# A change to a kernel

A Trainium2 kernel in Tile for eight cores. Each change is traced through the code before it is run; then its result is given, and at the end why.

## The inputs

From the reference program:

~~~python
kernel_name = 'mk_macaron_d2_jaxref_r8_038523'
~~~

The reference program's inputs, by name, type and shape, before any split over the cores:

~~~text
L0_attn_x: bfloat16 [16, 512, 128]
L0_attn_qkv_w: bfloat16 [128, 128]
L0_attn_temp: bfloat16 [16, 1]
L0_attn_out_w: bfloat16 [128, 128]
L0_attn_out_b: bfloat16 [128]
L0_ffn_W1: bfloat16 [4, 128, 512]
L0_ffn_b1: bfloat16 [4, 512]
L0_ffn_W2: bfloat16 [4, 512, 128]
L0_ffn_b2: bfloat16 [4, 128]
L0_ffn_Wg: bfloat16 [128, 4]
L0_ffn_bg: bfloat16 [4]
L1_attn_w_qkv: bfloat16 [128, 384]
L1_attn_w_proj: bfloat16 [128, 128]
L1_attn_b_proj: bfloat16 [128]
L1_ffn_expert_sel: bfloat16 [32, 128]
L1_ffn_keys: bfloat16 [32, 128, 64]
L1_ffn_values: bfloat16 [32, 64, 128]
~~~

## The kernel

This version passes the check below.

~~~python
import ml_dtypes
import numpy as np
from concourse import mybir
F32 = mybir.dt.float32
BF = mybir.dt.bfloat16
OP = mybir.AluOpType
ACT = mybir.ActivationFunctionType
AX = mybir.AxisListType
N = 512
T = 4
NB = 2
H = 16
HD = 8
OFFSET = 8.0
WARM = 14
SAFE = 60.0
CK = 400
def input_shard_spec():
    return {"L0_attn_x": (("core_a", "core_b", "hbm"), None, None)}
def _consts():
    c = np.arange(128)
    d = c % HD
    theta = 1.0 / 10000.0 ** (np.arange(0, HD, 2, dtype=np.float32) / HD) * 3.0
    ang = np.arange(N, dtype=np.float32)[None, :] * theta[d // 2][:, None].astype(np.float32)
    cos, sin = np.cos(ang), np.sin(ang)
    ident = np.eye(128)
    mean = np.full((128, 128), 1.0 / 128)
    ones = np.ones((128, 128))
    sel = (c[:, None] // HD == np.arange(H)[None, :]).astype(np.float32)
    return np.concatenate([ident, mean, ones, sel, cos, sin], axis=1).astype(ml_dtypes.bfloat16)
def kernel(tc, ins, outs):
    nc = tc.nc
    V, S, G, P = nc.vector, nc.scalar, nc.gpsimd, nc.tensor
    out = outs[0]
    ins = {k: v[tuple(slice(None) for _ in v.shape)] for k, v in ins.items()}
    carr = _consts()
    cdram = nc.inline_tensor(carr, name="mk_consts")
    from contextlib import ExitStack
    with ExitStack() as es:
        pool = lambda name, bufs, **k: es.enter_context(tc.tile_pool(name=name, bufs=bufs, **k))
        import concourse.bass as bass
        W = pool("w", 1)
        X = pool("x", 1)
        wk = pool("wk", 4)
        xw = pool("xw", 2)
        wk3 = pool("wk3", 5)
        big = pool("big", 3)
        hp = pool("hp", 4)
        pp = pool("pp", 6)
        dr = pool("dr", 2, space=bass.MemoryType.DRAM)
        psS = pool("psS", 2, space=bass.MemoryType.PSUM)
        psY = pool("psY", 2, space=bass.MemoryType.PSUM)
        psH = pool("psH", 2, space=bass.MemoryType.PSUM)
        xv = ins["L0_attn_x"]
        xb = [X.tile([128, T, 128], BF, name=f"xin{b}") for b in range(NB)]
        def ldx(b):
            nc.sync.dma_start(out=xb[b][:], in_=xv[b].rearrange("(t p) d -> p t d", p=128))
        ldx(0)
        cst = W.tile([128, CK], BF, name="cst")
        nc.scalar.dma_start(out=cst[:], in_=cdram[:, 0:CK])
        ident, cmean, ones = cst[:, 0:128], cst[:, 128:256], cst[:, 256:384]
        selm = cst[:, 384:400]
        wg = W.tile([128, 4], BF, name="wg")
        nc.sync.dma_start(out=wg[:], in_=ins["L0_ffn_Wg"])
        w1 = W.tile([128, 4, 512], BF, name="w1")
        w1v = ins["L0_ffn_W1"].rearrange("e d f -> d e f")
        nc.sync.dma_start(out=w1[:, 0:1, :], in_=w1v[:, 0:1, :])
        b1r = W.tile([16, 128], BF, name="b1r")
        nc.scalar.dma_start(out=b1r[:], in_=ins["L0_ffn_b1"].rearrange("e (c p) -> (e c) p", p=128))
        bg = W.tile([128, 4], BF, name="bg")
        nc.scalar.dma_start(out=bg[:], in_=ins["L0_ffn_bg"].partition_broadcast(128))
        ldx(1)
        nc.sync.dma_start(out=w1[:, 1:4, :], in_=w1v[:, 1:4, :])
        w2 = W.tile([128, 16, 128], BF, name="w2")
        w2v = ins["L0_ffn_W2"].rearrange("e (c p) d -> p (e c) d", p=128)
        nc.sync.dma_start(out=w2[:, 0:8, :], in_=w2v[:, 0:8, :])
        b2 = W.tile([128, 4, 128], BF, name="b2")
        nc.scalar.dma_start(out=b2[:], in_=ins["L0_ffn_b2"].partition_broadcast(128))
        nc.sync.dma_start(out=w2[:, 8:16, :], in_=w2v[:, 8:16, :])
        qkvo = W.tile([128, 2, 128], BF, name="qkvo")
        nc.sync.dma_start(out=qkvo[:, 0, :], in_=ins["L0_attn_qkv_w"])
        nc.sync.dma_start(out=qkvo[:, 1, :], in_=ins["L0_attn_out_w"])
        obb = W.tile([128, 2, 128], BF, name="obb")
        nc.sync.dma_start(out=obb[:, 0, :], in_=ins["L0_attn_out_b"].partition_broadcast(128))
        nc.sync.dma_start(out=obb[:, 1, :], in_=ins["L1_attn_b_proj"].partition_broadcast(128))
        temp = W.tile([128, 16], BF, name="temp")
        nc.sync.dma_start(out=temp[:], in_=ins["L0_attn_temp"].rearrange("h o -> (h o)").partition_broadcast(128))
        esel = W.tile([32, 128], BF, name="esel")
        nc.sync.dma_start(out=esel[:], in_=ins["L1_ffn_expert_sel"])
        keys = W.tile([128, 16, 2, 64], BF, name="keys")
        for h in range(2):
            nc.sync.dma_start(
                out=keys[:, :, h, :],
                in_=ins["L1_ffn_keys"][16 * h : 16 * h + 16].rearrange("c d f -> d c f"),
            )
        vals = W.tile([128, 16, 128], BF, name="vals")
        for h in range(2):
            nc.sync.dma_start(
                out=vals[64 * h : 64 * h + 64, :, :],
                in_=ins["L1_ffn_values"][16 * h : 16 * h + 16].rearrange("c f d -> f c d"),
            )
        wqkv = W.tile([128, 3, 128], BF, name="wqkv")
        nc.sync.dma_start(out=wqkv[:], in_=ins["L1_attn_w_qkv"].rearrange("c (s o) -> c s o", s=3))
        wproj = W.tile([128, 128], BF, name="wproj")
        nc.sync.dma_start(out=wproj[:], in_=ins["L1_attn_w_proj"])
        cs = W.tile([128, 2, N], BF, name="cs")
        nc.sync.dma_start(out=cs[:], in_=cdram[:, CK:].rearrange("p (s n) -> p s n", s=2))
        zeros = W.tile([128, 512], BF, name="zeros")
        G.memset(zeros[:], 0.0)
        mhalf = W.tile([128, T], F32, name="mhalf")
        G.memset(mhalf[:], -0.5)
        warm = W.tile([128, T], F32, name="warm")
        G.tensor_tensor(warm[:], mhalf[:], mhalf[:], OP.mult)
        G.tensor_tensor(warm[:], warm[:], mhalf[:], OP.pow)
        wps = psH.tile([128, 512], F32, name="h")
        for _ in range(WARM):
            P.matmul(wps[:], zeros[:, 0:128], zeros[:], start=True, stop=True)
        vaug = [X.tile([128, T, H, HD + 1], BF, name=f"vaug{b}") for b in range(NB)]
        wqr = W.tile([128, 2, 128], BF, name="wqr")
        wT = W.tile([128, 2, 128], BF, name="wT")
        eselT = W.tile([128, 32], BF, name="eselT")
        selt0 = W.tile([128, 16], F32, name="selt0")
        b1 = W.tile([128, 16], F32, name="b1")
        tp = psH.tile([128, 16], BF, name="h")
        P.transpose(tp[:], b1r[:], ident[0:16, 0:16])
        V.tensor_copy(b1[:], tp[:])
        def setup_a0():
            tp = psH.tile([128, 2, 128], BF, name="h")
            for i in range(2):
                P.transpose(tp[:, i, :], qkvo[:, i, :], ident)
            V.tensor_copy(wT[:], tp[:])
            V.tensor_tensor(selt0[:], selm, temp[:], OP.mult)
        self32 = W.tile([128, H], F32, name="self32")
        def setup_f1():
            G.tensor_copy(self32[:], selm)
            for t in vaug:
                G.memset(t[:, :, :, HD : HD + 1], 1.0)
            tp = psH.tile([128, 32], BF, name="h")
            P.transpose(tp[:], esel[:], ident[0:32, 0:32])
            V.tensor_copy(eselT[:], tp[:])
            for s in range(2):
                src = wqkv[:, s, :].rearrange("c (i two) -> c i two", two=2)
                dst = wqr[:, s, :].rearrange("c (i two) -> c i two", two=2)
                G.tensor_scalar(dst[:, :, 0:1], src[:, :, 1:2], -1.0, None, OP.mult)
                G.tensor_copy(dst[:, :, 1:2], src[:, :, 0:1])
        held = []
        def rel(i):
            if i is not None:
                held[i] = False
        xcur = list(xb)
        xf = [X.tile([128, T, 128], F32, name=f"xf{b}") for b in range(NB)]
        def layernorm(b, t0=0, nt=T, x=None):
            x = x or xcur[b]
            st = wk.tile([128, nt, 6], F32, name=f"st{nt}")
            mv = wk.tile([128, nt, 2], F32, name=f"mv{nt}")
            for t in range(nt):
                V.bn_stats(st[:, t, :], x[:, t0 + t, :])
                V.bn_aggr(mv[:, t, :], st[:, t, :])
            yield "V", 0.3 * nt, 0.2
            ve = wk.tile([128, nt], F32, name=f"ve{nt}")
            G.tensor_scalar(ve[:], mv[:, :, 1], 1e-5, None, OP.add)
            rs = wk.tile([128, nt], F32, name=f"rs{nt}")
            G.tensor_tensor(rs[:], ve[:], mhalf[:, 0:nt], OP.pow)
            yield "G", 0.3 + 0.25 * nt, 0.3
            xn = wk.tile([128, nt, 128], BF, name=f"xn{nt}")
            for t in range(nt):
                V.tensor_scalar(xn[:, t, :], x[:, t0 + t, :], mv[:, t, 0:1], rs[:, t : t + 1], OP.subtract, OP.mult)
            yield "V", 0.22 * nt, 0.2
            tp = psH.tile([128, nt, 128], BF, name="h")
            for t in range(nt):
                P.transpose(tp[:, t, :], xn[:, t, :], ident)
            xnT = wk3.tile([128, nt, 128], BF, name=f"xnT{nt}")
            V.tensor_copy(xnT[:], tp[:])
            yield "V", 0.2 + 0.07 * nt, 0.6
            return xnT
        def ffn0(b):
            xnT = yield from layernorm(b)
            x = xcur[b]
            xo = xf[b]
            hq = []
            def up(p):
                hps = psS.tile([128, 2, 512], F32, name="s")
                hT = hp.tile([128, 2, 512], BF, name="hT")
                for i in range(2):
                    c = 2 * p + i
                    P.matmul(hps[:, i, :], w1[:, c // 4, (c % 4) * 128 : (c % 4) * 128 + 128], xnT[:], start=True, stop=True)
                for i in range(2):
                    c = 2 * p + i
                    S.activation(hT[:, i, :], hps[:, i, :], ACT.Gelu, bias=b1[:, c : c + 1])
                hq.append(hT)
            up(0)
            lg = psH.tile([128, T, 4], F32, name="h")
            for t in range(T):
                P.matmul(lg[:, t, :], xnT[:, t, :], wg[:], start=True, stop=True)
            lgs = wk.tile([128, T, 4], F32, name="lgs")
            V.tensor_tensor(lgs[:], lg[:], bg[:].unsqueeze(1).broadcast_to([128, T, 4]), OP.add)
            mx = wk.tile([128, T], F32, name="mx")
            V.tensor_reduce(mx[:], lgs[:], AX.X, OP.max)
            oh = wk.tile([128, T, 4], F32, name="oh")
            V.tensor_tensor(oh[:], lgs[:], mx[:].unsqueeze(2).broadcast_to([128, T, 4]), OP.is_ge)
            V.tensor_scalar(oh[:], oh[:], 0.5, None, OP.mult)
            yield "S", 1.15, 0.3
            up(1)
            yield "S", 1.15, 0.3
            for e in range(4):
                ya = yield "acq"
                y = psY.tile([128, T, 128], F32, name="y")
                P.matmul(y[:], cmean, b2[:, e, :].unsqueeze(1).broadcast_to([128, T, 128]), start=True, stop=False,
                         skip_group_check=True)
                for half in range(2):
                    p = 2 * e + half
                    if p + 2 < 8:
                        up(p + 2)
                    hT = hq[p]
                    for i in range(2):
                        c = 2 * half + i
                        for t in range(T):
                            P.matmul(y[:, t, :], hT[:, i, t * 128 : (t + 1) * 128], w2[:, e * 4 + c, :],
                                     start=False, stop=(c == 3), skip_group_check=True)
                    yield "S", 1.15, 0
                src = x if e == 0 else xo
                for t in range(T):
                    V.scalar_tensor_tensor(xo[:, t, :], y[:, t, :], oh[:, t, e : e + 1], src[:, t, :], OP.mult, OP.add)
                rel(ya)
                yield "V", 1.0, 0
            xcur[b] = xo
        def attn0(b):
            xnT = yield from layernorm(b)
            x = xcur[b]
            G.tensor_tensor(x[:], x[:], obb[:, 0, :].unsqueeze(1).broadcast_to([128, T, 128]), OP.add)
            wTp = psS.tile([128, 512], F32, name="s")
            P.matmul(wTp[:], wT[:, 0, :], xnT[:], start=True, stop=True)
            ya = yield "acq"
            wtk = psY.tile([128, T, 128], F32, name="y")
            for t in range(T):
                P.matmul(wtk[:, t, :], xnT[:, t, :], wT[:, 0, :], start=True, stop=True)
            w2T = wk.tile([128, T, 128], BF, name="w2T")
            nrm = wk.tile([128, 1], F32, name="nrm")
            S.activation(w2T[:], wTp[:], ACT.Square, accum_out=nrm[:])
            w2k = wk.tile([128, T, 128], BF, name="w2k")
            S.activation(w2k[:], wtk[:], ACT.Square)
            inv = wk.tile([128, 1], F32, name="inv")
            V.tensor_scalar(inv[:], nrm[:], 1e-24, None, OP.max)
            V.reciprocal(inv[:], inv[:])
            selt = wk.tile([128, 16], BF, name="selt")
            V.tensor_scalar(selt[:], selt0[:], inv[:], None, OP.mult)
            yield "S", 1.2, 0.8
            sp = psH.tile([128, T, 16], F32, name="h")
            for t in range(T):
                P.matmul(sp[:, t, :], w2T[:, t, :], selt[:], start=True, stop=True)
            smx = wk.tile([128, T], F32, name="smx")
            V.tensor_reduce(smx[:], sp[:], AX.X, OP.max)
            sd = wk.tile([128, T, 16], F32, name="sd")
            V.tensor_tensor(sd[:], sp[:], smx[:].unsqueeze(2).broadcast_to([128, T, 16]), OP.subtract)
            th = wk.tile([128, T, 16], F32, name="th")
            S.activation(th[:], sd[:], ACT.Tanh, scale=0.5)
            nu = wk.tile([128, T, 16], F32, name="nu")
            V.tensor_scalar(nu[:], th[:], 1.0, None, OP.add)
            de = wk.tile([128, T, 16], F32, name="de")
            V.tensor_scalar(de[:], th[:], -1.0, 1.0, OP.mult, OP.add)
            V.reciprocal(de[:], de[:])
            V.tensor_tensor(nu[:], nu[:], de[:], OP.mult)
            sm = wk.tile([128, T], F32, name="sm")
            V.tensor_reduce(sm[:], nu[:], AX.X, OP.add)
            V.reciprocal(sm[:], sm[:])
            pi = wk.tile([128, T, 16], BF, name="pi")
            V.tensor_tensor(pi[:], nu[:], sm[:].unsqueeze(2).broadcast_to([128, T, 16]), OP.mult)
            yield "V", 2.5, 1.5
            dp = psH.tile([128, 2, 16], F32, name="h")
            for i in range(2):
                for t in range(T):
                    P.matmul(dp[:, i, :], w2k[:, t, :] if i == 0 else ones, pi[:, t, :], start=(t == 0), stop=(t == T - 1))
            dsel = wk.tile([128, 2], F32, name="dsel")
            junk = wk.tile([128, 2, 16], F32, name="junk")
            for i in range(2):
                V.scalar_tensor_tensor(junk[:, i, :], dp[:, i, :], 1.0, selm, OP.mult, OP.mult, accum_out=dsel[:, i : i + 1])
            att = wk.tile([128, 2], F32, name="att")
            V.tensor_scalar(att[:, 0:1], dsel[:, 1:2], 1e-8, None, OP.add)
            V.tensor_tensor(att[:, 1:2], att[:, 0:1], dsel[:, 0:1], OP.add)
            V.reciprocal(att[:, 1:2], att[:, 1:2])
            V.scalar_tensor_tensor(att[:, 0:1], att[:, 0:1], -1.0, att[:, 1:2], OP.mult, OP.mult)
            wo = wk.tile([128, 128], BF, name="wo")
            V.tensor_scalar(wo[:], wT[:, 1, :], att[:, 0:1], None, OP.mult)
            yield "V", 0.6, 0.5
            ot = wk.tile([128, T, 128], BF, name="ot")
            V.tensor_tensor(
                ot[:].rearrange("p t (h d) -> p (t h) d", d=HD),
                wtk[:].rearrange("p t (h d) -> p (t h) d", d=HD),
                pi[:].rearrange("p t h -> p (t h)").unsqueeze(2).broadcast_to([128, T * 16, HD]),
                OP.mult,
            )
            rel(ya)
            tp = psH.tile([128, T, 128], BF, name="h")
            for t in range(T):
                P.transpose(tp[:, t, :], ot[:, t, :], ident)
            oT = wk.tile([128, T, 128], BF, name="oT")
            V.tensor_copy(oT[:], tp[:])
            yield "V", 1.2, 1.0
            ya = yield "acq"
            y = psY.tile([128, T, 128], F32, name="y")
            for t in range(T):
                P.matmul(y[:, t, :], oT[:, t, :], wo[:], start=True, stop=True)
            V.tensor_tensor(x[:], y[:], x[:], OP.add)
            rel(ya)
            yield "V", 0.6, 0.6
        def ffn1(b, hf, final):
            t0 = 2 * hf
            x = xg[b] if final else xcur[b]
            xnT = yield from layernorm(b, t0, 2, x)
            lg = psH.tile([128, 2, 32], F32, name="h")
            for t in range(2):
                P.matmul(lg[:, t, :], xnT[:, t, :], eselT[:], start=True, stop=True)
            lgs = wk.tile([128, 2, 32], F32, name="lg1")
            V.tensor_copy(lgs[:], lg[:])
            th = wk.tile([128, 2, 32], F32, name="th1")
            S.activation(th[:], lg[:], ACT.Tanh, scale=0.5)
            m8 = wk.tile([128, 2, 8], F32, name="m8")
            for t in range(2):
                V.max(m8[:, t, :], lgs[:, t, :])
            V.tensor_scalar(th[:], th[:], 1.0, 0.25, OP.add, OP.mult)
            V.tensor_tensor(lgs[:], lgs[:], m8[:, :, 3:4].broadcast_to([128, 2, 32]), OP.is_ge)
            g = wk.tile([128, 2, 32], BF, name="g")
            V.tensor_tensor(g[:], th[:], lgs[:], OP.mult)
            yield "V", 0.7, 0.9
            gp = psH.tile([32, 2, 128], BF, name="h")
            for t in range(2):
                P.transpose(gp[:, t, :], g[:, t, :], ident)
            gT = wk.tile([32, 256], BF, name="gT")
            V.tensor_copy(gT[:], gp[:])
            gd = dr.tile([32, 256], BF, name="gd")
            nc.sync.dma_start(out=gd[:], in_=gT[:])
            gbc = big.tile([128, 16, 256], BF, name="gbc")
            for q in range(2):
                for h in range(2):
                    nc.sync.dma_start(
                        out=gbc[64 * h : 64 * h + 64, 8 * q : 8 * q + 8, :],
                        in_=gd[16 * h + 8 * q : 16 * h + 8 * q + 8, :].partition_broadcast(64),
                    )
            yield "V", 0.2, 6.0
            ya = yield "acq"
            y = psY.tile([128, 2, 128], F32, name="y")
            P.matmul(y[:], cmean, zeros[:, 0:256], start=True, stop=False, skip_group_check=True)
            for p in range(8):
                hps = psH.tile([128, 2, 256], F32, name="h")
                for i in range(2):
                    P.matmul(hps[:, i, :], keys[:, 2 * p + i, :, :], xnT[:], start=True, stop=True)
                hg = hp.tile([128, 2, 256], BF, name="hg")
                V.scalar_tensor_tensor(hg[:], hps[:], 0.0, gbc[:, 2 * p : 2 * p + 2, :], OP.max, OP.mult)
                for i in range(2):
                    for t in range(2):
                        P.matmul(y[:, t, :], hg[:, i, t * 128 : (t + 1) * 128], vals[:, 2 * p + i, :],
                                 start=False, stop=(p == 7 and i == 1), skip_group_check=True)
                yield "V", 0.62, 0
            dst = mine[:, b, t0 : t0 + 2, :] if final else x[:, t0 : t0 + 2, :]
            V.tensor_tensor(dst, y[:], x[:, t0 : t0 + 2, :], OP.add)
            rel(ya)
            yield "V", 0.35, 0.5
        qkm = X.tile([128, NB, 2, 2], F32, name="qkm")
        flag = X.tile([1, 1], mybir.dt.int32, name="flag")
        xg = [X.tile([128, T, 128], F32, name=f"xg{b}") for b in range(NB)]
        def guard():
            mq = wk.tile([128, NB, 2], F32, name="mq")
            V.tensor_reduce(mq[:], qkm[:], AX.X, OP.max)
            pr = wk.tile([128, NB], F32, name="pr")
            V.tensor_tensor(pr[:], mq[:, :, 0], mq[:, :, 1], OP.mult)
            bound = psH.tile([1, NB, H], F32, name="h")
            for b in range(NB):
                P.matmul(bound[:, b, :], pr[:, b : b + 1], self32[:], start=True, stop=True)
            bm = wk.tile([1, 1], F32, name="bm")
            V.tensor_reduce(bm[:], bound[:], AX.XY, OP.max)
            V.tensor_scalar(flag[:], bm[:], SAFE * float(HD) ** 0.5, None, OP.is_gt)
        qT = [X.tile([128, N], BF, name=f"qT{b}") for b in range(NB)]
        kh = [X.tile([128, H, N], BF, name=f"kh{b}") for b in range(NB)]
        def qkv1(b, hf):
            t0 = 2 * hf
            sl = slice(256 * hf, 256 * hf + 256)
            xnT = yield from layernorm(b, t0, 2)
            x = xcur[b]
            G.tensor_tensor(x[:, t0 : t0 + 2, :], x[:, t0 : t0 + 2, :],
                            obb[:, 1, :].unsqueeze(1).broadcast_to([128, 2, 128]), OP.add)
            tt = []
            for i, w in enumerate((wqkv, wqr)):
                qp = psH.tile([128, 2, 256], F32, name="h")
                for s in range(2):
                    P.matmul(qp[:, s, :], w[:, s, :], xnT[:], start=True, stop=True)
                t1 = wk.tile([128, 2, 256], BF, name=f"rt{i}")
                V.tensor_tensor(t1[:], qp[:], cs[:, i, sl].unsqueeze(1).broadcast_to([128, 2, 256]), OP.mult)
                tt.append(t1)
            vp = psH.tile([128, 2, 128], F32, name="h")
            for t in range(2):
                P.matmul(vp[:, t, :], xnT[:, t, :], wqkv[:, 2, :], start=True, stop=True)
            V.tensor_tensor(qT[b][:, sl], tt[0][:, 0, :], tt[1][:, 0, :], OP.add)
            kr = wk.tile([128, 256], BF, name="kr")
            V.tensor_tensor(kr[:], tt[0][:, 1, :], tt[1][:, 1, :], OP.add)
            V.tensor_reduce(qkm[:, b, 0, hf : hf + 1], qT[b][:, sl], AX.X, OP.max, apply_absolute_value=True)
            V.tensor_reduce(qkm[:, b, 1, hf : hf + 1], kr[:], AX.X, OP.max, apply_absolute_value=True)
            for h in range(H):
                (G if h % 4 == 3 else V).tensor_scalar(kh[b][:, h, sl], kr[:], self32[:, h : h + 1], None, OP.mult)
            V.tensor_copy(vaug[b][:, t0 : t0 + 2, :, 0:8], vp[:].rearrange("p t (h d) -> p t h d", d=HD))
            yield "V", 2.8, 1.0
        def attn1(b, qh):
            x = xcur[b]
            t0 = 2 * qh
            sl = slice(256 * qh, 256 * qh + 256)
            va = vaug[b]
            ya = yield "acq"
            o = psY.tile([128, 2, H, 16], F32, name="y")
            pend = []
            def av():
                h, pe = pend.pop(0)
                for t in range(2):
                    for kt in range(T):
                        P.matmul(o[:, t, h, 0 : HD + 1], pe[:, kt, t * 128 : (t + 1) * 128], va[:, kt, h, :],
                                 start=(kt == 0), stop=(kt == T - 1))
            for h in range(H):
                s = psS.tile([128, T, 256], F32, name="s")
                for kt in range(T):
                    P.matmul(s[:, kt, :], kh[b][:, h, kt * 128 : (kt + 1) * 128], qT[b][:, sl], start=True, stop=True)
                pe = pp.tile([128, T, 256], BF, name="pe")
                S.activation(pe[:], s[:], ACT.Exp, scale=float(HD) ** -0.5)
                pend.append((h, pe))
                yield "S", 0.92, 0
                if len(pend) > 1:
                    av()
            av()
            rc = wk.tile([128, 2, H, 1], F32, name="rc")
            V.reciprocal(rc[:], o[:, :, :, HD : HD + 1])
            on = wk.tile([128, 2, 128], BF, name="on")
            V.tensor_tensor(on[:].rearrange("p t (h d) -> p t h d", d=HD), o[:, :, :, 0:HD],
                            rc[:].broadcast_to([128, 2, H, HD]), OP.mult)
            rel(ya)
            yield "V", 0.6, 1.0
            tp = psH.tile([128, 2, 128], BF, name="h")
            for t in range(2):
                P.transpose(tp[:, t, :], on[:, t, :], ident)
            oT = wk.tile([128, 2, 128], BF, name="oT1")
            V.tensor_copy(oT[:], tp[:])
            y = psH.tile([128, 2, 128], F32, name="h")
            for t in range(2):
                P.matmul(y[:, t, :], oT[:, t, :], wproj[:], start=True, stop=True)
            V.tensor_tensor(xg[b][:, t0 : t0 + 2, :], y[:], x[:, t0 : t0 + 2, :], OP.add)
            yield "V", 1.5, 2.0
        def exact_attn1(b):
            sc = float(HD) ** -0.5
            for t in range(T):
                on = xw.tile([128, 128], BF, name="xon")
                for h in range(H):
                    sp = psS.tile([128, N], F32, name="s")
                    P.matmul(sp[:], qT[b][:, t * 128 : (t + 1) * 128], kh[b][:, h, :], start=True, stop=True)
                    mx = xw.tile([128, 1], F32, name="xmx")
                    V.tensor_reduce(mx[:], sp[:], AX.X, OP.max)
                    V.tensor_scalar(mx[:], mx[:], -sc, None, OP.mult)
                    pe = xw.tile([128, N], BF, name="xpe")
                    S.activation(pe[:], sp[:], ACT.Exp, bias=mx[:], scale=sc)
                    tp = psH.tile([128, T, 128], BF, name="h")
                    for kt in range(T):
                        P.transpose(tp[:, kt, :], pe[:, kt * 128 : (kt + 1) * 128], ident)
                    pT = xw.tile([128, T, 128], BF, name="xpT")
                    V.tensor_copy(pT[:], tp[:])
                    o = psY.tile([128, HD + 1], F32, name="y")
                    for kt in range(T):
                        P.matmul(o[:], pT[:, kt, :], vaug[b][:, kt, h, 0 : HD + 1], start=(kt == 0), stop=(kt == T - 1))
                    rc = xw.tile([128, 1], F32, name="xrc")
                    V.reciprocal(rc[:], o[:, HD : HD + 1])
                    V.tensor_scalar(on[:, h * HD : (h + 1) * HD], o[:, 0:HD], rc[:], None, OP.mult)
                tp = psH.tile([128, 128], BF, name="h")
                P.transpose(tp[:], on[:], ident)
                oT = xw.tile([128, 128], BF, name="xoT")
                V.tensor_copy(oT[:], tp[:])
                y = psY.tile([128, 128], F32, name="y")
                P.matmul(y[:], oT[:], wproj[:], start=True, stop=True)
                V.tensor_tensor(xg[b][:, t, :], y[:], xcur[b][:, t, :], OP.add)
        mine = X.tile([128, NB, T, 128], BF, name="mine")
        def ship(b, t0, nt, q):
            every = X.tile([128, 8, nt * 128], BF, name=f"every{b}{t0}")
            with tc.collective(replica_groups=[list(range(8))], shared_outs=[every[:]], sems=1) as cc:
                (recv,) = cc.sems
                inc = cc.remote_dma_broadcast_einops(
                    every[:], mine[:, b, t0 : t0 + nt, :].rearrange("p t d -> p (t d)"), remote_sem=recv, repeat="R p f -> S p R f"
                )
                cc.wait_inc(recv, inc, acquire=[every[:]])
            dst = out.rearrange("(r b) (t p) d -> b p t r d", b=NB, p=128)[b]
            for t in range(nt):
                q.dma_start(out=dst[:, t0 + t], in_=every[:, :, t * 128 : (t + 1) * 128])
        tasks = {}
        def task(name, gen, deps, bias=0.0):
            tasks[name] = [gen, deps, bias]
        for b in range(NB):
            off = OFFSET * b
            task(("f0", b), ffn0(b), [], off)
            task(("a0", b), attn0(b), [("f0", b)])
            task(("f0b", b), ffn0(b), [("a0", b)])
            for hf in range(2):
                task(("f1", b, hf), ffn1(b, hf, False), [("f0b", b)])
                task(("qkv", b, hf), qkv1(b, hf), [("f1", b, hf)])
            for qh in range(2):
                task(("a1", b, qh), attn1(b, qh), [("qkv", b, 0), ("qkv", b, 1)] + ([("a1", b, 0)] if qh else [("a1", 0, 1)] if b else []))
                task(("f1b", b, qh), ffn1(b, qh, True), [("a1", b, qh)])
        last = tasks.pop(("f1b", 1, 1))
        done, clock, free = {}, {}, {"V": 0.0, "S": 0.0, "G": 0.0}
        todo, live, send, waiting = dict(tasks), {}, {}, []
        n_setup = 0
        while todo or live:
            for k in list(todo):
                gen, deps, bias = todo[k]
                if all(d in done for d in deps):
                    live[k] = gen
                    clock[k] = max([done[d] for d in deps] + [bias])
                    send[k] = None
                    del todo[k]
            if waiting and (len(held) < 2 or not held[-2]):
                k = waiting.pop(0)
                send[k] = len(held)
                held.append(True)
                clock[k] = max(clock[k], now)
            else:
                k = min((q for q in live if q not in waiting), key=lambda q: clock[q])
                now = clock[k]
            if k[0] == "a0" and n_setup == 0:
                setup_a0()
                n_setup = 1
            if k[0] == "f0b" and n_setup == 1:
                setup_f1()
                n_setup = 2
            try:
                r = live[k].send(send[k])
                send[k] = None
                if r == "acq":
                    waiting.append(k)
                    continue
                eng, dur, lat = r
                st = max(clock[k], free[eng])
                free[eng] = st + dur
                clock[k] = st + dur + lat
            except StopIteration:
                done[k] = clock[k]
                del live[k]
        guard()
        need = nc.values_load(flag[0:1, 0:1], min_val=0, max_val=1,
                              skip_runtime_bounds_check_because="a comparison result is 0 or 1")
        with tc.If(need > 0):
            for b in range(NB):
                exact_attn1(b)
            for b, hf in ((0, 0), (0, 1), (1, 0)):
                for r in ffn1(b, hf, True):
                    pass
        ship(0, 0, 4, nc.scalar)
        ship(1, 0, 2, nc.scalar)
        for r in last[0]:
            pass
        ship(1, 2, 2, nc.sync)
~~~

## The check

Each version is built for the chip and then run in the instruction-level simulator with its race detector on. The run must end, and the outputs must be finite and agree with the reference within bounds. A version can fail by a data race, a semaphore race, a deadlock, NaN or inf, wrong values, a read of memory that it has not written, or a refusal by the build. The simulator fills memory that was never written with NaN and refuses most reads of bytes that still belong to an earlier tile. Tile gives a tile its slot at its first write; tiles of one tag take their slots in the order in which the code first writes them, while other ready work may be reordered; a deadlock over slots is found when the kernel is built.

## Change 1, to the kernel above

~~~diff
--- before.py
+++ after.py
@@ -12,6 +12,7 @@
 H = 16
 HD = 8
 OFFSET = 8.0
+LAG = 3.0
 WARM = 14
 SAFE = 60.0
 CK = 400
@@ -156,22 +157,20 @@
             for t in range(nt):
                 V.bn_stats(st[:, t, :], x[:, t0 + t, :])
                 V.bn_aggr(mv[:, t, :], st[:, t, :])
-            yield "V", 0.3 * nt, 0.2
-            ve = wk.tile([128, nt], F32, name=f"ve{nt}")
-            G.tensor_scalar(ve[:], mv[:, :, 1], 1e-5, None, OP.add)
+            yield [("V", 0.27 * nt)]
             rs = wk.tile([128, nt], F32, name=f"rs{nt}")
-            G.tensor_tensor(rs[:], ve[:], mhalf[:, 0:nt], OP.pow)
-            yield "G", 0.3 + 0.25 * nt, 0.3
+            G.tensor_scalar(rs[:], mv[:, :, 1], 1e-5, -0.5, OP.add, OP.pow)
+            yield [("G", 1.0)]
             xn = wk.tile([128, nt, 128], BF, name=f"xn{nt}")
             for t in range(nt):
                 V.tensor_scalar(xn[:, t, :], x[:, t0 + t, :], mv[:, t, 0:1], rs[:, t : t + 1], OP.subtract, OP.mult)
-            yield "V", 0.22 * nt, 0.2
+            yield [("V", 0.2 * nt)]
             tp = psH.tile([128, nt, 128], BF, name="h")
             for t in range(nt):
                 P.transpose(tp[:, t, :], xn[:, t, :], ident)
             xnT = wk3.tile([128, nt, 128], BF, name=f"xnT{nt}")
             V.tensor_copy(xnT[:], tp[:])
-            yield "V", 0.2 + 0.07 * nt, 0.6
+            yield [("P", 0.07 * nt), ("V", 0.07 + 0.13 * nt)]
             return xnT
         def ffn0(b):
             xnT = yield from layernorm(b)
@@ -199,9 +198,9 @@
             oh = wk.tile([128, T, 4], F32, name="oh")
             V.tensor_tensor(oh[:], lgs[:], mx[:].unsqueeze(2).broadcast_to([128, T, 4]), OP.is_ge)
             V.tensor_scalar(oh[:], oh[:], 0.5, None, OP.mult)
-            yield "S", 1.15, 0.3
+            yield [("P", 0.53), ("S", 1.15), ("V", 0.5)], 1
             up(1)
-            yield "S", 1.15, 0.3
+            yield [("P", 0.53), ("S", 1.15)], 1
             for e in range(4):
                 ya = yield "acq"
                 y = psY.tile([128, T, 128], F32, name="y")
@@ -217,12 +216,12 @@
                         for t in range(T):
                             P.matmul(y[:, t, :], hT[:, i, t * 128 : (t + 1) * 128], w2[:, e * 4 + c, :],
                                      start=False, stop=(c == 3), skip_group_check=True)
-                    yield "S", 1.15, 0
+                    yield [("P", 1.06), ("S", 1.15)], 1
                 src = x if e == 0 else xo
                 for t in range(T):
                     V.scalar_tensor_tensor(xo[:, t, :], y[:, t, :], oh[:, t, e : e + 1], src[:, t, :], OP.mult, OP.add)
                 rel(ya)
-                yield "V", 1.0, 0
+                yield [("V", 0.8)], 0
             xcur[b] = xo
         def attn0(b):
             xnT = yield from layernorm(b)
@@ -244,7 +243,7 @@
             V.reciprocal(inv[:], inv[:])
             selt = wk.tile([128, 16], BF, name="selt")
             V.tensor_scalar(selt[:], selt0[:], inv[:], None, OP.mult)
-            yield "S", 1.2, 0.8
+            yield [("P", 0.53), ("S", 1.2), ("V", 0.3)]
             sp = psH.tile([128, T, 16], F32, name="h")
             for t in range(T):
                 P.matmul(sp[:, t, :], w2T[:, t, :], selt[:], start=True, stop=True)
@@ -265,7 +264,7 @@
             V.reciprocal(sm[:], sm[:])
             pi = wk.tile([128, T, 16], BF, name="pi")
             V.tensor_tensor(pi[:], nu[:], sm[:].unsqueeze(2).broadcast_to([128, T, 16]), OP.mult)
-            yield "V", 2.5, 1.5
+            yield [("P", 0.1), ("V", 0.4), ("S", 0.3), ("V", 1.2)]
             dp = psH.tile([128, 2, 16], F32, name="h")
             for i in range(2):
                 for t in range(T):
@@ -281,7 +280,7 @@
             V.scalar_tensor_tensor(att[:, 0:1], att[:, 0:1], -1.0, att[:, 1:2], OP.mult, OP.mult)
             wo = wk.tile([128, 128], BF, name="wo")
             V.tensor_scalar(wo[:], wT[:, 1, :], att[:, 0:1], None, OP.mult)
-            yield "V", 0.6, 0.5
+            yield [("P", 0.1), ("V", 0.7)]
             ot = wk.tile([128, T, 128], BF, name="ot")
             V.tensor_tensor(
                 ot[:].rearrange("p t (h d) -> p (t h) d", d=HD),
@@ -295,14 +294,14 @@
                 P.transpose(tp[:, t, :], ot[:, t, :], ident)
             oT = wk.tile([128, T, 128], BF, name="oT")
             V.tensor_copy(oT[:], tp[:])
-            yield "V", 1.2, 1.0
+            yield [("V", 0.6), ("P", 0.3), ("V", 0.6)]
             ya = yield "acq"
             y = psY.tile([128, T, 128], F32, name="y")
             for t in range(T):
                 P.matmul(y[:, t, :], oT[:, t, :], wo[:], start=True, stop=True)
             V.tensor_tensor(x[:], y[:], x[:], OP.add)
             rel(ya)
-            yield "V", 0.6, 0.6
+            yield [("P", 0.3), ("V", 0.6)]
         def ffn1(b, hf, final):
             t0 = 2 * hf
             x = xg[b] if final else xcur[b]
@@ -321,7 +320,7 @@
             V.tensor_tensor(lgs[:], lgs[:], m8[:, :, 3:4].broadcast_to([128, 2, 32]), OP.is_ge)
             g = wk.tile([128, 2, 32], BF, name="g")
             V.tensor_tensor(g[:], th[:], lgs[:], OP.mult)
-            yield "V", 0.7, 0.9
+            yield [("P", 0.05), ("V", 0.1), ("S", 0.3), ("V", 0.6)]
             gp = psH.tile([32, 2, 128], BF, name="h")
             for t in range(2):
                 P.transpose(gp[:, t, :], g[:, t, :], ident)
@@ -336,7 +335,7 @@
                         out=gbc[64 * h : 64 * h + 64, 8 * q : 8 * q + 8, :],
                         in_=gd[16 * h + 8 * q : 16 * h + 8 * q + 8, :].partition_broadcast(64),
                     )
-            yield "V", 0.2, 6.0
+            yield [("P", 0.1), ("V", 0.2), ("D", 1.0), ("L", 5.0)]
             ya = yield "acq"
             y = psY.tile([128, 2, 128], F32, name="y")
             P.matmul(y[:], cmean, zeros[:, 0:256], start=True, stop=False, skip_group_check=True)
@@ -350,11 +349,11 @@
                     for t in range(2):
                         P.matmul(y[:, t, :], hg[:, i, t * 128 : (t + 1) * 128], vals[:, 2 * p + i, :],
                                  start=False, stop=(p == 7 and i == 1), skip_group_check=True)
-                yield "V", 0.62, 0
+                yield [("P", 0.53), ("V", 0.62)], 1
             dst = mine[:, b, t0 : t0 + 2, :] if final else x[:, t0 : t0 + 2, :]
             V.tensor_tensor(dst, y[:], x[:, t0 : t0 + 2, :], OP.add)
             rel(ya)
-            yield "V", 0.35, 0.5
+            yield [("V", 0.35)]
         qkm = X.tile([128, NB, 2, 2], F32, name="qkm")
         flag = X.tile([1, 1], mybir.dt.int32, name="flag")
         xg = [X.tile([128, T, 128], F32, name=f"xg{b}") for b in range(NB)]
@@ -397,7 +396,7 @@
             for h in range(H):
                 (G if h % 4 == 3 else V).tensor_scalar(kh[b][:, h, sl], kr[:], self32[:, h : h + 1], None, OP.mult)
             V.tensor_copy(vaug[b][:, t0 : t0 + 2, :, 0:8], vp[:].rearrange("p t (h d) -> p t h d", d=HD))
-            yield "V", 2.8, 1.0
+            yield [("P", 0.8), ("V", 5.0)]
         def attn1(b, qh):
             x = xcur[b]
             t0 = 2 * qh
@@ -419,7 +418,7 @@
                 pe = pp.tile([128, T, 256], BF, name="pe")
                 S.activation(pe[:], s[:], ACT.Exp, scale=float(HD) ** -0.5)
                 pend.append((h, pe))
-                yield "S", 0.92, 0
+                yield [("P", 0.55), ("S", 0.92), ("P", 0.2)], 1
                 if len(pend) > 1:
                     av()
             av()
@@ -429,7 +428,7 @@
             V.tensor_tensor(on[:].rearrange("p t (h d) -> p t h d", d=HD), o[:, :, :, 0:HD],
                             rc[:].broadcast_to([128, 2, H, HD]), OP.mult)
             rel(ya)
-            yield "V", 0.6, 1.0
+            yield [("P", 0.2), ("V", 0.7)]
             tp = psH.tile([128, 2, 128], BF, name="h")
             for t in range(2):
                 P.transpose(tp[:, t, :], on[:, t, :], ident)
@@ -439,7 +438,7 @@
             for t in range(2):
                 P.matmul(y[:, t, :], oT[:, t, :], wproj[:], start=True, stop=True)
             V.tensor_tensor(xg[b][:, t0 : t0 + 2, :], y[:], x[:, t0 : t0 + 2, :], OP.add)
-            yield "V", 1.5, 2.0
+            yield [("P", 0.15), ("V", 0.2), ("P", 0.15), ("V", 0.35)]
         def exact_attn1(b):
             sc = float(HD) ** -0.5
             for t in range(T):
@@ -497,7 +496,7 @@
                 task(("a1", b, qh), attn1(b, qh), [("qkv", b, 0), ("qkv", b, 1)] + ([("a1", b, 0)] if qh else [("a1", 0, 1)] if b else []))
                 task(("f1b", b, qh), ffn1(b, qh, True), [("a1", b, qh)])
         last = tasks.pop(("f1b", 1, 1))
-        done, clock, free = {}, {}, {"V": 0.0, "S": 0.0, "G": 0.0}
+        done, clock, free, ended = {}, {}, {}, {}
         todo, live, send, waiting = dict(tasks), {}, {}, []
         n_setup = 0
         while todo or live:
@@ -514,7 +513,7 @@
                 held.append(True)
                 clock[k] = max(clock[k], now)
             else:
-                k = min((q for q in live if q not in waiting), key=lambda q: clock[q])
+                k = min((q for q in live if q not in waiting), key=lambda q: clock[q] + LAG * q[1])
                 now = clock[k]
             if k[0] == "a0" and n_setup == 0:
                 setup_a0()
@@ -528,12 +527,20 @@
                 if r == "acq":
                     waiting.append(k)
                     continue
-                eng, dur, lat = r
-                st = max(clock[k], free[eng])
-                free[eng] = st + dur
-                clock[k] = st + dur + lat
+                steps, nxt = r if isinstance(r, tuple) else (r, None)
+                t = clock[k]
+                for n, (eng, dur) in enumerate(steps):
+                    st = max(t, free.get(eng, 0.0)) if eng != "L" else t
+                    if n == nxt:
+                        clock[k] = st
+                    t = st + dur
+                    free[eng] = t
+                    t += 0.15
+                if nxt is None:
+                    clock[k] = t
+                ended[k] = t
             except StopIteration:
-                done[k] = clock[k]
+                done[k] = ended[k]
                 del live[k]
         guard()
         need = nc.values_load(flag[0:1, 0:1], min_val=0, max_val=1,
~~~

### Trace

1. The diff, hunk by hunk.
   - `LAG = 3.0`: a Python constant.
   - `layernorm`: tiles `ve4`/`ve2` go. `rs` is now written by one `G.tensor_scalar(rs[:], mv[:, :, 1], 1e-5, -0.5, OP.add, OP.pow)`. Yields become lists.
   - `ffn0`, `attn0`, `ffn1`, `qkv1`, `attn1`: only yields change, some to `(list, index)`. No tile, shape or operand moves.
   - Scheduler: `free` starts empty, `ended` is added, the pick adds `LAG * q[1]`, the cost loop walks steps, and `done[k] = ended[k]`. This changes the order in which the generators emit code, and so the first-write order of tags `y`, `s`, `h`, `hT`, `gbc`, `xnT2` and `xn2`.

2. Is the fused GpSimd instruction legal and correct? Input `mv[:, :, 1]` is [128, nt] F32 in SBUF with a step of 2 elements; output `rs` is [128, nt] F32 in SBUF. No PSUM is touched, so the rule that GpSimd cannot reach PSUM is not met. Two immediates and two ops already occur in `V.tensor_scalar(th[:], th[:], 1.0, 0.25, ...)`, and GpSimd `tensor_scalar` and GpSimd `pow` both occur in the old code. The Trainium skill does not list ALU ops per engine. The value is (var + 1e-5)^-0.5, the same formula; var is non-negative, so no NaN. `mv` is written by `bn_aggr` on VectorE before it. `rs` feeds `rs[:, t : t + 1]` as an F32 scalar pointer. `mhalf` remains, written before `warm`. The removed `ve` has no other reader.

3. Does the Python protocol hold? `yield [("V", 0.27 * nt)]` sends a list; `yield [...], 1` sends a 2-tuple. `steps, nxt = r if isinstance(r, tuple) else (r, None)` unpacks both. `r == "acq"` is tested earlier. First trip: layernorm of `("f0", 0)`, steps [("V", 1.08)], `free.get("V", 0.0)` is 0, `t` = 1.08, then 1.23; `clock` = 1.23. Middle trip: `[("P", 1.06), ("S", 1.15)], 1`: `n == 1` sets `clock` to the start of the S step, `ended` to the end. Last trip of `ffn0`: `[("V", 0.8)], 0` sets `clock` to the V start. All indices lie inside their lists. `ended[k]` is set before any StopIteration, since every generator has a yield other than `acq`. The names `t`, `n`, `st` are locals of `kernel`; the generators bind their own. `q[1]` is `b` in every key. The loops `for r in last[0]` and `for r in ffn1(...)` ignore the yields, and `ya` is None there, which `rel` accepts.

4. Can `min` see an empty sequence? That needs every live task waiting while `held[-2]` is True. Its owner holds a psY tile, and each generator calls `rel(ya)` before its next `acq`. The owner is therefore live and not waiting, and `now` was set by an earlier pick. Closed.

5. Tag `y`, 2 slots. A new grant requires `held[-2]` False, so the tile two back has all its reads already emitted when the next is written. The lag does not touch that condition, so `y` is in program order under any order of tasks.

6. Tag `s`, 2 slots of 4 KiB (2 banks): `up` and `attn1` read their tile in the same step. `attn0` writes `wTp` before `acq` and reads it after. If another task emits two `up` calls meanwhile, `wTp` may still hold its slot, since its reader, the Square into `w2T`, is emitted later. Does that reader depend on anything blocked? It needs only `wTp`, a `w2T` slot (4, at most two tasks) and `nrm`; it does not need `wtk` or `y`. It is ready work that Tile may bring forward. Both `attn0` waiting together leaves the same escape.

7. Tag `hT`, 4 slots. Each `ffn0` keeps two across a yield, and now two `ffn0` may interleave differently: x1, x2, y1, y2 live, then `up(p + 2)` writes a fifth. The emitter holds its own psY tile at that point, already opened by the `cmean` matmul, and its `hq[p]` is live. The matmuls that read `hq[p]` need only `hT` and that `y`, so they release a slot. At `up(0)` and `up(1)` at most two of the other task are live, a total of 4. Tag `hg` is consumed in its own step.

8. Tags of half tasks. Per `b`, two halves, and chains `f1` → `qkv` → `a1` → `f1b`, so at most four half layernorms are live: `mv2`, `rs2`, `xn2` have 4 slots, `xnT2` has 5. No overflow.

9. Tag `gbc`, 3 slots, is where the lag could hurt: four `ffn1` can be live, and the fourth `gbc` waits for one of the first three to finish. A cycle would need the fourth to get `y` before any of the three has finished. Is that reachable? Every `gbc` passes step ("D", 1.0), and `free["D"]` makes each end at least 1.0 after the one emitted before; the same 5.0 follows. At most two of the four share a `b`, so the fourth has a companion of its own `b` among the first three, with the same lag and an earlier clock. That companion asks for `y` first, in the FIFO `waiting`. It then likely finishes and gives its `gbc` slot to the fourth. A cycle is unlikely.

10. Tag `h`, 2 slots: in the generators every tile is written and read between two yields, with `ffn1`'s `hps` read by one `V.scalar_tensor_tensor` per `p`. `pe` has 6 slots and `pend` at most 2 entries. `gd` is read in its own step.

11. Are setup tiles written before their readers under the new order? `setup_a0` runs before the first `a0` step, so `wT` and `selt0` precede `attn0`. `setup_f1` runs before the first `f0b` step; `eselT`, `wqr`, `self32` and the ones column of `vaug` are read only in `f1`, `qkv`, `a1` and `f1b`, whose `deps` contain `f0b` through the chain, and after the loop. `a1` needs both `qkv` halves emitted, so `kh`, `qT`, `vaug` are complete. `f1b` follows its `a1`, so `xg` halves exist. `deps` are tested by membership of `done`, not by time. PSUM accumulation: the bank of `y` is opened once by the `cmean` matmul with `start=True`; the Trainium skill's PSUM page says that clears bits over the whole bank and quadrants, and no other group shares that bank, whatever interleaves.

12. `guard`, the `tc.If` block and the three `ship` calls stay after the loop, unchanged; no semaphore is handwritten in the diff.

13. Weighing: the change reorders emission and fuses one rsqrt. The riskiest new access is the fourth `gbc` write under the lag, made unlikely to block by the ("D", 1.0) serialization and the FIFO `waiting`. The residual doubt is a build refusal of the two-op `pow` on GpSimd, which no page supports. The forecast is a pass.

Verdict before the run: it passes the check (chance of passing: 86 in 100).

### Result

The version was refused by the build.

~~~text
AssertionError: tensor_scalar on nc.gpsimd: op0=add and op1=pow must each be one of bypass, add, subtract, mult, max, min, is_equal, is_gt, is_ge, is_le, is_lt, the Pool engine's TENSOR_SCALAR op set (neuron-cc: NCC_IXCG966 "Instruction engine check failed (Pool)"; a bit-vector op pair is a Vector-engine-only form there, NCC_IBIR766). not_equal and the bit-vector ops run on nc.vector.tensor_scalar; divide, pow, mod and abs_max on neither engine's tensor_scalar
~~~

## Trying a fix

The message refuses `G.tensor_scalar(rs[:], mv[:, :, 1], 1e-5, -0.5, OP.add, OP.pow)` in `layernorm`: of its two ops, `op0=add` is in the Pool engine's TENSOR_SCALAR set and `op1=pow` is not, and pow is on neither engine's `tensor_scalar`. Step 2 took the GpSimd `pow` of the earlier code for support, but both uses there are `G.tensor_tensor(..., OP.pow)`, another instruction. The change set the refusal off when it fused the add with that power. Moving the call to `V` would therefore be refused as well. A repair has to supply the add as a one-op `tensor_scalar` and the power as a `tensor_tensor` against `mhalf`, which holds -0.5 in [128, T] F32. That restores the `ve` tile and its two instructions; the new yields, the lag and the scheduler stay. No other `tensor_scalar` in the kernel takes pow.

~~~diff
--- before.py
+++ after.py
@@ -159,6 +159,8 @@
                 V.bn_aggr(mv[:, t, :], st[:, t, :])
             yield [("V", 0.27 * nt)]
+            ve = wk.tile([128, nt], F32, name=f"ve{nt}")
+            G.tensor_scalar(ve[:], mv[:, :, 1], 1e-5, None, OP.add)
             rs = wk.tile([128, nt], F32, name=f"rs{nt}")
-            G.tensor_scalar(rs[:], mv[:, :, 1], 1e-5, -0.5, OP.add, OP.pow)
+            G.tensor_tensor(rs[:], ve[:], mhalf[:, 0:nt], OP.pow)
             yield [("G", 1.0)]
             xn = wk.tile([128, nt, 128], BF, name=f"xn{nt}")
~~~

Both restored instructions passed the build in the kernel before the change, and `mhalf` is still written. `ve4` and `ve2` return with 4 small slots each, space the earlier kernel already had. The remaining risk is the new emission order, which the refusal hid: slots of `s`, `hT`, `gbc` and `xnT2` could form a cycle when the two batches interleave differently. The trace found escapes for these, so a pass is likely. Chance of passing: 84 in 100.

The patched version passed the check.

The run confirms that the one-op add and the `tensor_tensor` power pass the build, and that the new emission order passes the simulation with them; the patched version was not run on a chip. The patch cures the fault for the check. It gives up one part of the change, the fusion in `layernorm`, and keeps the yields, `LAG` and the scheduler. The try said that a repair "has to" restore the old pair; the message only forces the power out of `tensor_scalar`, and the pair is one form already known to build. No other printed line needs mending.

## Why change 1 failed

The rule that decides comes from the message: each op of a GpSimd `tensor_scalar` must itself be in the Pool engine's set for that instruction. Before the change the power ran only in `tensor_tensor`, with its exponent read from a memset tile, and the GpSimd `tensor_scalar` calls carried only `OP.add` or `OP.mult`. That split protected these lines. The builder's assertion stops the build, so the failing version was never simulated.

On a chip. The build refuses this version, so no program exists and nothing reaches a chip.

The trace in hindsight. Step 2 went wrong. It closed the fused line with "GpSimd `tensor_scalar` and GpSimd `pow` both occur in the old code", which assumes that an op legal in one instruction is legal in another. The old code gave a sign: two instructions, and the tile `mhalf` filled with -0.5 to feed the power as a tensor operand. That suggests a restriction but does not prove it; the op set stands only in the message. Step 13 named a build refusal as the residual doubt and still forecast a pass.

Step 11 is too broad on PSUM: a `cmean` matmul opens the bank once only in `ffn0` and `ffn1`. In `attn0` and `attn1` a tile of tag `y` takes several groups with `start=True` in one bank, on disjoint columns, each complete before the next opens.

Step 7 holds. Only `up(p + 2)`, whose task already holds its `y` tile, can write a fifth `hT`; `up(0)` and `up(1)` run before that task's first `acq`, and with two live `hT` of the other `ffn0` they make four. Steps 6 and 9 argued over slots without running the scheduler; the patched version keeps that order and passed.

To carry over. When an op is moved into a `tensor_scalar`, by a fusion or otherwise, check it against the op set of that instruction on that engine: GpSimd `tensor_tensor` accepts `pow`, and neither engine's `tensor_scalar` does. A constant tile that serves as a tensor exponent is a reason to ask why an immediate was not used.
